# A change to a kernel

A Trainium2 kernel in raw Bass. Each change is traced through the code before it is run; then its result is given, and at the end why.

## The inputs

The reference program's inputs, by name, type and shape:

~~~text
x: float32 [4, 512, 128]
ctx_1024: float32 [4, 32, 128]
mask_BxSxS2_bf1: bool [4, 512, 32]
mask_BxS2_bf1: bool [4, 32]
mask_BxS2_ff1: float32 [4, 32]
L0_xattn_qkv_w: float32 [384, 128]
L0_xattn_qkv_b: float32 [384]
L0_xattn_sa_out_w: float32 [128, 128]
L0_xattn_sa_out_b: float32 [128]
L0_xattn_in_proj_w: float32 [384, 128]
L0_xattn_in_proj_b: float32 [384]
L0_xattn_mha_out_w: float32 [128, 128]
L0_xattn_mha_out_b: float32 [128]
L0_xattn_lin1_w: float32 [512, 128]
L0_xattn_lin1_b: float32 [512]
L0_xattn_lin2_w: float32 [128, 512]
L0_xattn_lin2_b: float32 [128]
L0_xattn_ln1_g: float32 [128]
L0_xattn_ln1_b: float32 [128]
L0_xattn_ln2_g: float32 [128]
L0_xattn_ln2_b: float32 [128]
L0_xattn_ln3_g: float32 [128]
L0_xattn_ln3_b: float32 [128]
L0_ffn_w_switch: float32 [128, 8]
L0_ffn_b_switch: float32 [8]
L0_ffn_w1: float32 [8, 128, 512]
L0_ffn_b1: float32 [8, 512]
L0_ffn_w2: float32 [8, 512, 128]
L0_ffn_b2: float32 [8, 128]
L1_xattn_Wq: float32 [128, 128]
L1_xattn_Wkv: float32 [128, 256]
L1_xattn_Wo: float32 [128, 128]
L1_ffn_slot_query: float32 [1, 16, 128]
L1_ffn_d_Wq: float32 [128, 128]
L1_ffn_d_Wk: float32 [128, 128]
L1_ffn_d_Wv: float32 [128, 128]
L1_ffn_d_Wo: float32 [128, 128]
L1_ffn_d_bq: float32 [128]
L1_ffn_d_bk: float32 [128]
L1_ffn_d_bv: float32 [128]
L1_ffn_d_bo: float32 [128]
L1_ffn_c_Wq: float32 [128, 128]
L1_ffn_c_Wk: float32 [128, 128]
L1_ffn_c_Wv: float32 [128, 128]
L1_ffn_c_Wo: float32 [128, 128]
L1_ffn_c_bq: float32 [128]
L1_ffn_c_bk: float32 [128]
L1_ffn_c_bv: float32 [128]
L1_ffn_c_bo: float32 [128]
L1_ffn_e_ln_g: float32 [16, 128]
L1_ffn_e_ln_b: float32 [16, 128]
L1_ffn_e_W1: float32 [16, 128, 512]
L1_ffn_e_b1: float32 [16, 512]
L1_ffn_e_Wg: float32 [16, 128, 512]
L1_ffn_e_bg: float32 [16, 512]
L1_ffn_e_W2: float32 [16, 512, 128]
L1_ffn_e_b2: float32 [16, 128]
L2_xattn_Wq: float32 [64, 128]
L2_xattn_Wk: float32 [64, 128]
L2_xattn_Wv: float32 [64, 128]
L2_xattn_Wout: float32 [128, 64]
L2_ffn_w_g: float32 [128, 8]
L2_ffn_c_fc: float32 [8, 128, 512]
L2_ffn_c_proj: float32 [8, 512, 128]
L3_xattn_wq: float32 [128, 128]
L3_xattn_bq: float32 [128]
L3_xattn_wk: float32 [128, 128]
L3_xattn_bk: float32 [128]
L3_xattn_wv: float32 [128, 128]
L3_xattn_bv: float32 [128]
L3_xattn_wo: float32 [128, 128]
L3_xattn_bo: float32 [128]
L3_ffn_router_w: float32 [8, 128]
L3_ffn_w1: float32 [8, 128, 256]
L3_ffn_b1: float32 [8, 256]
L3_ffn_w2: float32 [8, 256, 128]
L3_ffn_b2: float32 [8, 128]
~~~

## The kernel

This version passes the check below. Parts that the changes do not touch are left out, as marked.

~~~python
from contextlib import ExitStack
import numpy as np
import concourse.bass as bass
from concourse import mybir
ALU = mybir.AluOpType
ACT = mybir.ActivationFunctionType
AX = mybir.AxisListType
F32 = mybir.dt.float32
BF16 = mybir.dt.bfloat16
F32R = mybir.dt.float32r
U8 = mybir.dt.uint8
U32 = mybir.dt.uint32
P = 128
B = 4
S = 512
D = 128
NK = 32
C = S // P
E = 8
# ... lines 20 to 78 left out
BUSY = 14
# ... lines 80 to 92 left out
def turns(k, t):
    return sum(len(tiles_of(i)) for i in range(k)) + sum(i <= t for i in tiles_of(k))
def wavefront(make, seq, late=None, rising=None):
# ... lines 96 to 178 left out
def build(nc, ins, out):
    ctx = ExitStack()
    with ctx:
        def sb(name, shape, dt=F32):
            return ctx.enter_context(nc.sbuf_tensor(name, shape, dt))
# ... lines 184 to 186 left out
        def sem(name):
            return ctx.enter_context(nc.semaphore(name))
# ... lines 189 to 195 left out
        xT = sb("xT", [P, B, S])
        qTR = under("qTR", [P, B, S])
# ... lines 198 to 215 left out
        moe_w = sb("moe_w", [P, E, 1024])
# ... lines 217 to 231 left out
        kr = under("kr", [P, NL0])
        kr_w = sb("kr_w", [P, NL0])
# ... lines 234 to 246 left out
        rz = sb("rz", [P, S])
        ring_flat = ring[:, :, :].rearrange("p a b -> p (a b)")
        w3 = moe_w[:, 0:E // 2, :].rearrange("p a (c n) -> p (a c) n", c=2)
        w1_high = {"m2": ring_r[:, :, :].rearrange("p a b -> p (a b)")[:, 0:E * 512].rearrange("p (e n) -> p e n", e=E),
                   "m3": moe_r[:, E // 2:E // 2 + E // 4, :].rearrange("p a (c n) -> p (a c) n", c=4)}
        w1_low = {"m2": moe_r[:, :, 0:512],
                  "m3": moe_r[:, 0:E // 2, :].rearrange("p a (c n) -> p (a c) n", c=2)[:, :, 0:256]}
        VB["L3"] = ring_flat[:, E * 512:E * 512 + B * D].rearrange("p (b w) -> p b w", b=B)
        KB["L3"] = r.rearrange("p (b c) d -> p b (c d)", b=B)
# ... lines 256 to 265 left out
        kf_t = xT[:, 0, 0:2 * B * NK]
# ... lines 267 to 272 left out
        lg = sb("lg", [P, B * C, E])
        lg2 = sb("lg2", [P, B * C, E])
        ga = sb("ga", [P, B * C, E])
# ... lines 276 to 281 stand in the diff
        gm = sb("gm", [P, B * C])
        gs = sb("gs", [P, B * C])
        gate = sb("gate", [P, B * C, E])
        slot = sb("slot", [P, 2 * B * C])
        have = sb("have", [P, 2 * B * C])
# ... lines 287 to 319 left out
        hid = flat[:, 2570:7690].rearrange("p (g f n) -> p g f n", g=2, f=4)
# ... lines 321 to 324 left out
        tok_d = {"m2": nc.dram_tensor("tok2", (E * CAP2, D + 1), F32, kind="Internal").ap()}
        res_d = {"m0": nc.dram_tensor("res0", (B * S, D), F32, kind="Internal").ap(),
                 "m2": nc.dram_tensor("res2", (2 * B * S, D), F32, kind="Internal").ap()}
        ps = [ctx.enter_context(nc.psum_tensor(f"ps{i}", [P, 512], F32)) for i in range(8)]
# ... lines 329 to 345 left out
        gy_mm, gy_sb = sem("gy_mm"), sem("gy_sb")
# ... lines 347 to 355 left out
        tok_ready, turned, xT_ready = sem("tok_ready"), sem("turned"), sem("xT_ready")
# ... lines 357 to 366 left out
        h_mm, h_act, y_mm, y_used = sem("h_mm"), sem("h_act"), sem("y_mm"), sem("y_used")
        lg_mm, oh_ready, cum_mm = sem("lg_mm"), sem("oh_ready"), sem("cum_mm")
        gate_e, gate_ep, gate_ready, gT_mm, gT_sb, gb_mm = (sem(n) for n in ("gate_e", "gate_ep", "gate_ready", "gT_mm", "gT_sb", "gb_mm"))
        centred = sem("centred")
        dq_mm, qblk_ready, dv_mm, dv_sb, da_mm, att_ready = (
            sem(n) for n in ("dq_mm", "qblk_ready", "dv_mm", "dv_sb", "da_mm", "att_ready"))
# ... lines 373 to 379 stand in the diff
        def W(name):
            return sq[:, slice(*SQ_AT[name])]
        def V(name, i=0, n=None):
# ... lines 383 to 388 left out
        ident = K("ident")
        def bc(ap, shape, axes):
            for i in axes:
                ap = ap.unsqueeze(i)
            return ap.to_broadcast(shape)
        units0 = {"m0": 0, "whole": 4 * E, "m2": 4 * E + C * (B - 1)}
        done0 = {"m0": 0, "whole": E, "m2": E + B - 1}
        cols = lambda c: slice(P * c, P * c + P)
        KV = {"L0": 0, "CB": 1, "L3": 2}
# ... lines 398 to 405 left out
        def slot_unit(j):
# ... lines 407 to 409 left out
            if i < 2 * RING:
                return moe_w[:, :, :].rearrange("p a b -> p (a b)")[:, 1536 * (i - RING):1536 * (i - RING + 1)][:, at]
            if i == 2 * RING:
                return kv[:, at]
            return kr_w[:, at] if j % 3 < 2 else rz[:, :]
        EY_ALL = 2 * SE // 3 + QK
        PLACED = {"m0": dict(cap=CAP0, eg=2, ranks=1, whole=0), "m2": dict(cap=CAP2, eg=1, ranks=2, whole=1)}
        for a in PLACED.values():
            a["nb"] = a["cap"] // P
            a["n"] = E - a["whole"]
# ... lines 420 to 424 left out
        done0["last"] = done0["m2"] + PLACED["m2"]["n"] * PLACED["m2"]["nb"]
# ... lines 426 to 429 left out
        def moe_load(sp, name, w, F, done):
            for e in range(E):
# ... lines 432 to 443 stand in the diff
        @block.sync
        def _(sp):
# ... lines 446 to 453 left out
            moe_load(sp, "m0", moe_w, 512, ld_m0)
            sp.wait_ge(zeroed, 1)
            for name, a in PLACED.items():
# ... lines 457 to 479 left out
            def rows_away():
                for t in range(B):
                    sp.wait_ge(tok_ready, 4 * told(ROW_TURN) + t + 1)
                    sp.wait_ge(tok_act, 4 * ROW_SCALE + t + 1)
                    sp.dma_start(row_d[t * S:(t + 1) * S, :].rearrange("(c p) d -> p c d", p=P), xn[:, C * t:C * t + C, :]).then_inc(rows_eb_out, 16)
            def placed_traffic(name, k):
# ... lines 486 to 489 left out
                for g in range(a["groups"] if name == "m2" else 0):
                    if g >= 2:
                        sp.wait_ge(gT_s, g0 + g - 1)
                    rows = slice((a["whole"] + g) * a["gb"] * P, (a["whole"] + g + 1) * a["gb"] * P)
                    sp.dma_start(xg[:, g % 2, 0:a["gb"] * (D + 1)].rearrange("p (b d) -> p b d", d=D + 1),
                                 tok_d[name][rows, :].rearrange("(p b) d -> p b d", p=P)).then_inc(g_ld[g % 2], 16)
                for i in range(2):
                    sp.wait_ge(gy_st[i], stores(name, (a["n"] + 1 - i) // 2))
                for t in range(B):
                    if name == "m0":
                        sp.dma_start(yg0[:, C * t:C * t + C, :], res_d[name][t * S:(t + 1) * S, :].rearrange("(c p) d -> p c d", p=P)).then_inc(back[t], 16)
                    else:
                        sp.dma_start(yg[:, t, :, :, :].rearrange("p k c d -> p (k c) d"),
                                     res_d[name][2 * t * S:2 * (t + 1) * S, :].rearrange("(p a) d -> p a d", p=P)).then_inc(back[t], 16)
# ... lines 504 to 518 left out
            sp.wait_ge(gy_mm, done0["last"] + 1)
# ... lines 520 to 525 left out
        def _(pe):
# ... lines 527 to 532 left out
            def turn(src, width, affine, fold):
# ... lines 534 to 561 left out
            def project(name):
# ... lines 563 to 565 left out
                width = w.shape[1]
                def stage(t):
                    pe.wait_ge(xT_ready, turns(k, t))
                    mm(ps[2 * t + 1][0:width, :], w, xT[:, t, :], start=True, stop=True).then_inc(proj_mm, 1)
                return stage
            def out_tokens(name):
                w = wout[name]
                width = w.shape[0]
                k = n["turn"] - 1
                tok = told(k)
                def stage(t):
                    if t not in tiles_of(k):
                        pe.wait_ge(tok_ready, 4 * tok + t + 1)
                    else:
                        pe.wait_ge(xT_ready, turns(k, t))
# ... lines 581 to 586 left out
            def up(f):
                k, blk = n["turn"] - 1, n["blk"]
                n["blk"] += 1
                def stage(t):
                    if f == 0:
                        pe.wait_ge(xT_ready, turns(k, t))
# ... lines 593 to 595 left out
                    mm(ps[2 * t + 1 - f % 2][:, :], W("L0l1")[:, cols(f)], xT[:, t, :], start=True, stop=True).then_inc(blk_mm[t], 1)
# ... lines 597 to 639 left out
            def prob(name, g0):
# ... lines 641 to 644 left out
                rows = PD // a["G"]
# ... lines 646 to 659 left out
            def mix(name):
# ... lines 661 to 687 left out
            def fscore(name):
                k, R = n["turn"] - 1, ATT[name]["R"]
                n["smax"] += 1
                def stage(t):
                    pe.wait_ge(xT_ready, turns(k, t))
# ... lines 693 to 700 left out
            def fout(name):
                k = n["turn"] - 1
                def stage(t):
                    pe.wait_ge(xT_ready, turns(k, t))
# ... lines 705 to 712 left out
            def router(name):
                k = n["turn"] - 1
                n["normed"] += name == "wr2"
                def stage(t):
                    pe.wait_ge(xT_ready, turns(k, t))
# ... lines 718 to 723 left out
            def values():
                k = n["turn"] - 1
                def stage(t):
                    pe.wait_ge(xT_ready, turns(k, t))
# ... lines 728 to 807 left out
            make = dict(sum=sum_fetched, turn=turn, project=project, fuse=fuse, keys=keys, out=out_tokens, up=up, down=down, score=score, maxima=maxima, prob=prob,
                        mix=mix, fscore=fscore, fsoft=fsoft, fout=fout, router=router, values=values, dscore=dscore, dturn=dturn,
                        daverage=daverage, count=count, invert=invert, scale=scale)
            def prepare(name, keys):
# ... lines 812 to 815 left out
                kb_, vb_ = (0, 1) if name == "L3" else (6, 7)
# ... lines 817 to 824 left out
                if name == "L3":
                    pe.wait_ge(k_sb, k + 1)
                    pe.wait_ge(v_sb, k + 1)
            def fold_weights():
# ... lines 829 to 837 left out
                mm(ps[5][:, P:P + E], rz[:, 0:P], W("wr2"), start=True, stop=True).then_inc(f_mm, 1)
            def fold_values():
                for b in range(B):
                    mm(ps[3][:, cols(b)], vf_t["L1"][:, b, :, :, :].rearrange("p c h k -> p (c h k)"), W("L1o"), start=True, stop=True)
                for b in range(B):
                    last = mm(ps[4][:, cols(b)], vf_t["L2"][:, b, :, :].rearrange("p c k -> p (c k)"), wout2[:, :], start=True, stop=True)
# ... lines 844 to 852 stand in the diff
                    last = mm(o[:, (c + 1) * E:], ones[:, :], bc(oh[:, nb + c, :], [P, nb - 1 - c, E], [1]),
                              start=False, stop=c == nb - 2)
                last.then_inc(cum_mm, 1)
            def keep_busy(bank, times):
                for _ in range(times):
                    mm(bank[:, :], ones[:, :], bc(tri[:, :], [P, C, P], [1]), start=True, stop=True)
            def product(o, high, low, x_high_, x_low_):
                mm(o, high, x_high_, start=True, stop=False)
                mm(o, high, x_low_, start=False, stop=False)
# ... lines 862 to 903 stand in the diff
                    fold_weights()
                if name == "m2":
                    whole_expert(loaded)
                    pe.wait_ge(idx_ready, 2 * B + 1)
# ... lines 908 to 919 stand in the diff
                    else:
                        pe.wait_ge(r_ld[g], 16 * gb)
                    if g >= 1:
                        pe.wait_ge(gT_s, g0 + g)
                    for b in range(gb):
                        last = nc.tensor.transpose(ps[b // 4][:, cols(b % 4)], xg[:, g % 2, b * (D + 1):b * (D + 1) + D] if name == "m2" else xg0[:, g * gb + b, :], ident)
                    last.then_inc(gT_m, 1)
                    n["g"] += 1
                def hidden(i, between=None):
                    g, e = i // eg, i + a["whole"]
                    pe.wait_ge(gT_s, g0 + g + 1)
                    at = (i % eg) * a["cap"]
                    if name == "m0" and i == 0:
                        pe.wait_ge(qblk_ready, 1)
                    for f in range(4):
                        if name == "m0" and i == 0 and f == 3:
                            pe.wait_ge(f_sb, 2)
                        if name == "m2" and i == 0 and f == 2:
                            turn_group(1)
                        for j in range(a["pieces"]):
                            u = n["h"] - h0
                            if u >= 4:
                                pe.wait_ge(h_act, n["h"] - 3)
                            tokens = slice(at + j * N, at + (j + 1) * N)
                            if name == "m2":
                                high, low = w1_high[name][:, e, cols(f)], w1_low[name][:, e, cols(f)]
                                product(ps[2 + u % 4][:, 0:N], high, low, xg_high[:, g % 2, tokens], xg_low[:, g % 2, tokens])
                            else:
                                mm(ps[2 + u % 4][:, 0:N], moe_w[:, e, cols(f)], xgT[:, g % 2, tokens],
                                   start=True, stop=True).then_inc(h_mm, 1)
                            n["h"] += 1
                        if between:
                            between(f)
                    if i % eg == eg - 1 and g + 2 < a["groups"]:
                        turn_group(g + 2)
                    return n["h"]
                def results(i, units, blocks=range(nb)):
                    e = i + a["whole"]
                    pe.wait_ge(h_act, units)
                    for b in blocks:
# ... lines 960 to 965 stand in the diff
                                      start=f == 0, stop=f == 3 and bias is None)
                        if bias is not None:
                            last = mm(o, ident[0:E, e:e + 1].to_broadcast([E, P]), bias[:, :], start=False, stop=True)
                        last.then_inc(gy_mm, 1)
                turn_group(0)
                units = hidden(0)
# ... lines 972 to 974 left out
                for i in range(early):
                    nxt = hidden(i + 1) if i + 1 < a["n"] else None
                    results(i, units)
                    units = nxt
                if name == "m0":
                    fold_values()
                else:
                    between = lambda f: results(early, units, (range(0, 2), range(2, 4), range(4, nb), ())[f])
                    results(early + 1, hidden(early + 1, between))
            def mix_product(e, t, f, bank):
                product(bank, w1_high["m3"][:, e, cols(f)], w1_low["m3"][:, e, cols(f)], qTR[:, t, :], xnR[:, t, :])
                n["h"] += 1
            mix_units = []
            def first():
                def stage(t):
# ... lines 990 to 996 stand in the diff
                return stage
            make["first"] = first
            def mixture(w, F, loaded, bias):
                FC = F // P
                units = list(mix_units)
                def hidden(i):
                    e, t = divmod(i, B)
                    for f in range(FC):
                        pe.wait_ge(h_act, n["h"] - 5)
                        mix_product(e, t, f, ps[(i * FC + f) % 6][:, :])
                    return n["h"]
                def outputs(i):
                    pe.wait_ge(h_act, units[i])
                    if i >= B:
                        pe.wait_ge(y_used, B + i - 1)
                    elif i >= 2:
# ... lines 1013 to 1019 left out
                def gates_turned():
                    pe.wait_ge(gate_ready, 1)
                    pe.wait_ge(y_used, 3)
                    nc.tensor.transpose(ps[6][:, 0:P], gate[:, :, :].rearrange("p a b -> p (a b)"), ident).then_inc(gT_mm, 1)
# ... lines 1024 to 1034 left out
                pe.wait_ge(h_act, units[B - 1])
# ... lines 1036 to 1045 left out
            def slot_experts():
# ... lines 1047 to 1053 left out
                nc.tensor.transpose(ps[2][:, 0:P], hrow, ident).then_inc(slot_mm, 1)
# ... lines 1055 to 1084 left out
                nc.tensor.transpose(ps[7][:, 0:P], orow[:, :], ident).then_inc(slot_mm, 1)
# ... lines 1086 to 1089 left out
            pe.wait_ge(gy_st[1], stores("m0", PLACED["m0"]["n"] // 2))
            keep_busy(ps[2], BUSY - 4)
# ... lines 1092 to 1094 left out
            placed("m2", 1, ld_m2, None, ["L3"])
            whole_expert(ld_m2, True)
            keep_busy(ps[2], BUSY_RETURN)
# ... lines 1098 to 1100 left out
        def _(act):
            A = nc.scalar.activation
            n = dict(turn=0, proj=0, blk=0, h=0, moe=0, norm=0, scale=0, smax=0)
            def turn(src, width, affine, fold):
                k = n["turn"]
                n["turn"] += 1
                def stage(t):
                    if t not in tiles_of(k):
                        return
                    act.wait_ge(turned, turns(k, t))
                    if affine:
                        A(xT[:, t, :], ps[2 * t][:, :], ACT.Identity, bias=V("b" + affine), scale=V("g" + affine)).then_inc(xT_ready, 1)
                    elif src == "soft":
# ... lines 1114 to 1120 stand in the diff
                            A(qTR[:, t, :], ps[2 * t][:, :], ACT.Identity).then_inc(x_high, 1)
                return stage
            def project(name):
# ... lines 1124 to 1126 left out
                def stage(t):
                    act.wait_ge(proj_mm, 4 * k + t + 1)
                    A(qT[:, t, :], ps[2 * t + 1][:, :], ACT.Identity, bias=V(bias) if bias else 0.0).then_inc(proj_ready, 1)
                    if name in ("L0q", "CBq", "L3q"):
                        A(qR[:, t, :], ps[2 * t + 1][:, :], ACT.Identity,
                          bias=V(bias) if bias else 0.0).then_inc(qR_ready, 1)
                return stage
            def prob(name, g0):
# ... lines 1135 to 1138 left out
                def stage(t):
                    if name == "L3":
                        act.wait_ge(set_up, 3)
                    bias = m3c[:, t:t + 1] if name == "L3" else 0.0
                    for g in range(g0, g0 + m):
                        act.wait_ge(blk_mm[t], blk + g - g0 + 1)
                        A(big[0:RB, g, t, :], ps[2 * t + 1 - g % 2][0:RB, :], ACT.Exp, bias=bias, scale=a["scale"]).then_inc(blk_sb[t], 1)
# ... lines 1146 to 1159 left out
            def up(f):
                blk = n["blk"]
                n["blk"] += 1
                def stage(t):
                    act.wait_ge(blk_mm[t], blk + 1)
                    A(big[:, f, t, :], ps[2 * t + 1 - f % 2][:, :], ACT.Relu, bias=V("L0bl1", f)).then_inc(blk_sb[t], 1)
# ... lines 1166 to 1174 left out
            def dturn():
                def stage(t):
                    for g in range(2):
                        act.wait_ge(dp_mm[t], g + 1)
                        A(big[:, 2 + g, t, :], ps[2 * t + 1 - g][:, :], ACT.Identity).then_inc(dp_sb[t], 1)
# ... lines 1180 to 1196 left out
            def round_keys(name):
                a = ATT[name]
                if name == "CB":
                    for t in range(B):
                        act.wait_ge(kb_ready, B * KV[name] + t + 1)
                        A(KR[name][0:a["PD"], t, :], KB[name][0:a["PD"], t, :], ACT.Identity).then_inc(kr_ready, 1)
                    return
                act.wait_ge(kb_ready, B * KV[name] + B)
                A(KR[name][0:a["PD"], :, :], KB[name][0:a["PD"], :, :], ACT.Identity).then_inc(kr_ready, B)
# ... lines 1206 to 1212 left out
            def chances():
                act.wait_ge(gate_e, n["moe"] + 1)
                A(ga[:, :, :], ga[:, :, :], ACT.Exp).then_inc(gate_ep, 1)
                n["moe"] += 1
            def whole_expert(fn, tiles):
                for t in tiles:
                    if t == B - 1:
                        act.wait_ge(gy_mm, done0["last"] - PLACED["m2"]["nb"])
                    elif t >= 2:
                        act.wait_ge(gy_mm, done0["whole"] + t - 1)
                    for f in range(4):
                        act.wait_ge(h_mm, n["h"] + 1)
                        A(hid[:, t % 2, f, 0:S], ps[2 + f][:, :], fn).then_inc(h_act, 1)
                        n["h"] += 1
            def placed(name, k, fn, bias):
                a = PLACED[name]
                for i in range(a["n"]):
# ... lines 1230 to 1232 left out
                    if i >= 2 or name == "m2":
                        act.wait_ge(gy_mm, done0[name] + (a["steps"] * (i - 1) if i else -1))
                    for f in range(4):
                        for j in range(a["pieces"]):
                            u = n["h"] - units0[name]
                            act.wait_ge(h_mm, n["h"] + 1)
                            A(hid[:, i % 2, f, j * a["N"]:(j + 1) * a["N"]], ps[2 + u % 4][:, 0:a["N"]], fn,
                              bias=V(bias, e * 4 + f) if bias else 0.0).then_inc(h_act, 1)
                            n["h"] += 1
            def mix_unit(e, t, f):
                act.wait_ge(h_mm, n["h"] + 1)
                bank = ps[2 * t + f] if e == 0 else ps[(2 * (e * B + t) + f) % 6]
                A(big[:, 2 * (e % 2) + f, t, :], bank[:, :], ACT.Gelu, bias=V("m3b1", 2 * e + f)).then_inc(h_act, 1)
# ... lines 1246 to 1252 left out
            def mixture():
                for i in range(B, E * B):
                    if i == LEAD + B - 1:
                        act.wait_ge(gT_mm, 1)
                        A(gateT, ps[6][:, 0:P], ACT.Identity).then_inc(gT_sb, 1)
# ... lines 1258 to 1274 left out
            A(eu, uu, ACT.Silu).then_inc(e_silu, 1)
            act.wait_ge(e_h, 2)
            A(eg, gg, ACT.Silu).then_inc(e_silu, 1)
# ... lines 1278 to 1287 left out
        def _(dve):
# ... lines 1289 to 1359 left out
            def turn(src, width, affine, fold):
# ... lines 1361 to 1363 left out
            def score(name, u):
# ... lines 1365 to 1368 left out
                def stage(t):
# ... lines 1370 to 1372 left out
                    v.tensor_reduce(mx[:, c0:c0 + cpu, 0:H], src, AX.X, ALU.max).then_inc(s_max[t], 1)
# ... lines 1374 to 1381 left out
            def fscore(name):
                n["smax"] += 1
                smax, H = n["smax"], ATT[name]["H"]
                def stage(t):
# ... lines 1386 to 1391 left out
                    v.tensor_tensor(soft(name, t), soft(name, t), bc(top, [P, C, H, NK], [3]), ALU.subtract).then_inc(s_max[t], 1)
# ... lines 1393 to 1403 left out
            def mix(name):
# ... lines 1405 to 1422 left out
                def stage(t):
# ... lines 1424 to 1431 left out
                    v.tensor_tensor(xT[:, t, :], ps[2 * t][:, :], rz[:, :], ALU.mult).then_inc(tok_ready, 1)
# ... lines 1433 to 1518 left out
            def prepared(name):
# ... lines 1520 to 1525 left out
                o, i_ = kts[0:a["PD"], 0:B * a["nk"]], ps[kb_][0:a["PD"], 0:B * a["nk"]]
                b = {"L0": "L0bk", "L3": "L3bk", "CB": "CBbk"}.get(name)
                if b:
                    v.tensor_scalar(o, i_, V(b), None, ALU.add).then_inc(k_sb, 1)
                else:
                    v.tensor_copy(o, i_).then_inc(k_sb, 1)
                dve.wait_ge(v_mm, k + 1)
                RB, PD = a["RB"], a["PD"]
                o = vr[0:RB, :, 0:PD]
                i_ = ps[vb_][0:RB, 0:B * PD].rearrange("p (b d) -> p b d", b=B)
                b = {"L0": "L0mvb", "L3": "L3vb", "CB": "CBvb"}.get(name)
                if b:
                    v.tensor_tensor(o, i_, bc(ROW(b)[0:RB, :], [RB, B, PD], [1]), ALU.add).then_inc(v_sb, 1)
                else:
                    v.tensor_copy(o, i_).then_inc(v_sb, 1)
            def fuse():
                def stage(t):
                    if t == 0:
                        dve.wait_ge(fuse_mm, 1)
                        v.tensor_tensor(W("L0v"), ps[7][:, 0:D], ident, ALU.add).then_inc(fused, 1)
# ... lines 1546 to 1561 left out
                        v.tensor_copy(ones[:, :], K("ones"))
                return stage
            def up(f):
                if f != 1:
                    return None
                def stage(t):
                    if t == 0:
# ... lines 1569 to 1574 left out
                        v.tensor_tensor(both, both, bc(gm[:, 0:2], [P, 2, D], [2]), ALU.subtract).then_inc(centred, 1)
                return stage
            make = dict(count=count, stats=stats, scale=scale, turn=turn, score=score, maxima=maxima, fscore=fscore, fsoft=fsoft, router=router,
                        up=up, values=values, dscore=dscore, dnorm=normed, daverage=daverage, mix=mix, fuse=fuse, keys=keys, heads=heads)
# ... lines 1579 to 1608 left out
            def set_masks():
                dve.wait_ge(ld_s, 16 * (6 + 4))
                for i_ in range(2):
                    v.tensor_scalar(madd_t[:, :, 2 * i_:2 * i_ + 2, :],
                                    mask_tok[:, :, :].rearrange("p (t j i) k -> p t i j k", j=2, i=2)[:, :, i_, :, :], -1.0, BIG, ALU.add, ALU.mult)
                v.tensor_scalar(madd2[:, :, :], mask2[:, :, :], -1.0, BIG, ALU.add, ALU.mult)
                v.tensor_scalar(m3c[:, :], mask3c[:, :], -1.0, 1e4, ALU.add, ALU.mult)
                v.tensor_copy(row0_r[:, :], ident[:, 0:1])
                v.tensor_scalar(m3r[:, :, :], mask3[:, :, :], -1.0, 1e4 / ATT["L3"]["scale"], ALU.add, ALU.mult).then_inc(set_up, 1)
            def second_largest(normed=True):
                v.scalar_tensor_tensor(out=lg2[:, :, :], in0=oh[:, 0:nb, :], scalar=-BIG, in1=lg[:, :, :],
                                       op0=ALU.mult, op1=ALU.add)
                i = v.tensor_tensor(ga[:, :, :], lg[:, :, :], bc(gm[:, :], [P, nb, E], [2]), ALU.subtract)
                n["two"] += 1
                if normed:
# ... lines 1624 to 1637 stand in the diff
                g0 = 0 if name == "m0" else PLACED["m0"]["groups"]
                def group(g):
                    dve.wait_ge(gT_m, g0 + g + 1)
                    if g >= 2:
                        dve.wait_ge(h_mm, units0[name] + 4 * a["pieces"] * eg * (g - 1))
                    for j in range(0, gb_, 4):
                        m = min(4, gb_ - j)
                        piece = slice(j * P, (j + m) * P)
                        if name == "m2":
                            link(v.tensor_copy(xg_high[:, g % 2, piece], ps[j // 4][:, 0:m * P]))
                            v.tensor_tensor(xg_low[:, g % 2, piece], ps[j // 4][:, 0:m * P], xg_high[:, g % 2, piece].bitcast(F32),
                                            ALU.subtract)
                        else:
                            i = v.tensor_copy(xgT[:, g % 2, piece], ps[j // 4][:, 0:m * P])
                    if name == "m2":
                        number = xg[:, g % 2, 0:gb_ * (D + 1)].rearrange("p (b d) -> p b d", d=D + 1)[:, :, D]
                        at = 40 + (a["whole"] + g) * gb_
# ... lines 1655 to 1658 left out
                group(1)
                for i_ in range(a["n"]):
                    g = i_ // eg
# ... lines 1662 to 1670 stand in the diff
                    if name == "m0":
                        for c in range(2 * i_, 2 * i_ + 2):
                            i = v.scalar_tensor_tensor(out=x[:, c, :], in0=xn[:, c, :], scalar=drop[:, c:c + 1], in1=x[:, c, :],
                                                       op0=ALU.mult, op1=ALU.add)
                        link(i)
                    if i_ >= 2 or k:
                        dve.wait_ge(gy_st[i_ % 2], stores(name, i_ // 2))
                    for b in range(nb_):
                        q = i_ * nb_ + b
                        dve.wait_ge(gy_mm, done0[name] + q + 1)
                        v.tensor_copy(ysb[:, i_ % 2, cols(b)], ps[6 + q % 2][:, cols(0)]).then_inc(gy_sb, 1)
# ... lines 1682 to 1721 left out
            link(v.tensor_scalar(hrow, orow[:, :], mv[:, 0, 0:1], rstd[:, 0:1], ALU.subtract, ALU.mult))
# ... lines 1723 to 1741 left out
            dve.wait_ge(slot_mm, 5)
            v.tensor_copy(oT[:, :, :].rearrange("p b (k j) -> p b k j", j=4),
                          slot_cols(ps[7][:, 0:P], "b k j")[:, :, 0:QK, :]).then_inc(slot_rows, 1)
# ... lines 1745 to 1758 stand in the diff
            places(ps[1][:, E:(nb + 1) * E].rearrange("p (c e) -> p c e", e=E), slice(nb, 2 * nb), CAP2, "base2")
            link(v.tensor_tensor(lg2[:, :, :], lg2[:, :, :], ga[:, :, :], ALU.mult))
            link(v.tensor_reduce(gs[:, :], lg2[:, :, :], AX.X, ALU.add))
            link(v.reciprocal(gs[:, :], gs[:, :]))
            link(v.tensor_tensor(lg2[:, :, :], lg2[:, :, :], bc(gs[:, :], [P, nb, E], [2]), ALU.mult))
            for k in range(2):
                kk = slice(nb * k, nb * (k + 1))
# ... lines 1766 to 1777 stand in the diff
            for c in range(nb - C, nb):
                i = v.scalar_tensor_tensor(out=x[:, c, :], in0=whole_y[:, c, :], scalar=have[:, c:c + 1], in1=x[:, c, :],
                                           op0=ALU.mult, op1=ALU.add)
            link(i)
            v.tensor_tensor(b2_blocks, bc(b2m3[:, :], [P, C, D], [1]), bc(K("chunk"), [P, C, D], [2]), ALU.mult)
            wavefront(make, SEQ3, "mix")
            dve.wait_ge(lg_read, B)
            first_largest(lg[:, :, :], oh[:, 0:nb, :], slice(0, nb))
# ... lines 1786 to 1788 left out
            first_largest(lg2[:, :, :], oh[:, nb:2 * nb, :], slice(0, nb))
            dve.wait_ge(oh_ready, 2 * B + 3)
            link(v.tensor_tensor(lg2[:, :, :], oh[:, 0:nb, :], oh[:, nb:2 * nb, :], ALU.add))
            dve.wait_ge(gate_ep, 2)
            link(v.tensor_reduce(gs[:, :], ga[:, :, :], AX.X, ALU.add))
# ... lines 1794 to 1796 left out
            link(v.tensor_reduce(gs[:, :], lg2[:, :, :], AX.X, ALU.add))
# ... lines 1798 to 1806 left out
        def _(pool):
# ... lines 1808 to 1815 left out
            def rstd_of(rows, t, width, done):
                tt = slice(C * t, C * t + width)
                link(g_.tensor_scalar(rstd[0:rows, tt], mv[0:rows, tt, 1], EPS, None, ALU.add))
                g_.tensor_tensor(rstd[0:rows, tt], rstd[0:rows, tt], half[0:rows, 0:width], ALU.pow).then_inc(done, 1)
# ... lines 1820 to 1836 left out
            def turn(src, width, affine, fold):
# ... lines 1838 to 1860 left out
            def up(f):
# ... lines 1862 to 1869 left out
            def maxima(name):
                if name not in ("CB", "L3"):
                    return None
                mix, w, width, loaded = ("m2", moe_w, 512, ld_m2) if name == "CB" else ("m3", w3, 256, ld_m3)
                def stage(t):
                    if t == 0:
# ... lines 1876 to 1882 stand in the diff
                g_.tensor_tensor(w1_low[mix][:, e, :], w[:, e, 0:width], w1_high[mix][:, e, :].bitcast(F32),
                                 ALU.subtract).then_inc(split, 1)
            def fscore(name):
                if name != "L2":
                    return None
                return lambda t: split_expert("m2", moe_w, 512, E // 2 + t)
            def router(name):
                n["scale"] += name == "wr2"
# ... lines 1891 to 1897 stand in the diff
                def stage(t):
                    pool.wait_ge(oh_ready, t + 1)
                    tt = slice(C * t, C * t + C)
                    g_.tensor_tensor(named[:, tt, :, :], bc(oh[:, tt, :], [P, C, 2, E], [2]),
# ... lines 1902 to 1904 left out
            def gather():
                pool.wait_ge(rows_ready, 1)
                pool.wait_ge(rows_eb_out, 16 * B)
                for e in range(E):
                    g_.indirect_dma_start(out=xg0[:, e, :], out_offset=None, in_=row_d,
                                          in_offset=bass.IndirectOffsetOnAxis(ap=rows_at[:, e:e + 1], axis=0), bounds_check=B * S - 1,
# ... lines 1911 to 1913 left out
            def send(name, j):
                g_.indirect_dma_start(out=tok_d[name], out_offset=bass.IndirectOffsetOnAxis(ap=to_slot[:, j:j + 1], axis=0),
                                      in_=xs[:, j % (B * C), :], in_offset=None, bounds_check=E * PLACED[name]["cap"] - 1,
# ... lines 1917 to 1981 left out
            def deliver(name, seen):
                a = PLACED[name]
                for i in range(a["n"]):
                    for b in range(a["nb"]):
                        pool.wait_ge(gy_sb, done0[name] + i * a["nb"] + b + 1)
# ... lines 1987 to 2001 left out
            pool.wait_ge(turned, turns(TURNS_TO_SLOTS - 1, B - 1))
# ... lines 2003 to 2020 left out
def kernel(**inputs):
# ... lines 2022 to 2051 left out
    rows = {
# ... lines 2053 to 2085 left out
~~~

## The check

Each version is built for the chip and then run in the instruction-level simulator with its race detector on. The run must end, and the outputs must be finite and agree with the reference within bounds. A version can fail by a data race, a semaphore race, a deadlock, NaN or inf, wrong values, a read of memory that it has not written, or a refusal by the build. The simulator fills memory that was never written with NaN and refuses most reads of bytes that still belong to an earlier tile.

## Change 1, to the kernel above

~~~diff
--- before.py
+++ after.py
@@ -276,6 +276,7 @@
         gb = sb("gb", [P, 2 * B * C, E])
         gt = sb("gt", [P, B * C, E])
         oh = sb("oh", [P, 2 * B * C, E], BF16)
+        oh_sum = sb("oh_sum", [P, E], BF16)
         tri = sb("tri", [P, P], BF16)
         ones = sb("ones", [P, P], BF16)
         negmean = sb("negmean", [P, B * C])
@@ -373,7 +374,8 @@
         dmax, dnorm, dp_mm, dp_sb = (tile_sems(n) for n in ("dmax", "dnorm", "dp_mm", "dp_sb"))
         nm_ready, tok_act = sem("nm_ready"), sem("tok_act")
         kb_ready, kr_ready, b3_in, split = sem("kb_ready"), sem("kr_ready"), sem("b3_in"), sem("split")
-        x_high, x_low, low_ready = sem("x_high"), sem("x_low"), sem("low_ready")
+        x_high, x_low = sem("x_high"), sem("x_low")
+        whole_tok, whole_added = sem("whole_tok"), sem("whole_added")
         o_var, o_rstd = sem("o_var"), sem("o_rstd")
         slot_mm, slot_rows, slot_zero, e_h, e_silu, ey_use = (
             sem(n) for n in ("slot_mm", "slot_rows", "slot_zero", "e_h", "e_silu", "ey_use"))
@@ -432,12 +434,11 @@
                 sp.dma_start(w[:, e, 0:F], ins[name + "w1"][e]).then_inc(done, 16)
                 sp.dma_start(w[:, e, F:2 * F].rearrange("p (c n) -> p c n", n=D),
                              ins[name + "w2"][e].rearrange("(c p) n -> p c n", p=P)).then_inc(done, 16)
-        whole_low = kr[:, :].rearrange("p (a n) -> p a n", a=2)
         whole_y = xn
         def diagonal(j):
             if j < 24:
                 return ring_flat[:, E * 512 + B * D + P * j:E * 512 + B * D + P * (j + 1)]
-            return xT[:, B - 1, P * (j - 24):P * (j - 23)] if j < 28 else rz[:, P * (j - 28):P * (j - 27)]
+            return kr_w[:, P * (j - 24):P * (j - 23)] if j < 28 else rz[:, P * (j - 28):P * (j - 27)]
         def stores(name, experts):
             before = 0 if name == "m0" else 16 * PLACED["m0"]["nb"] * E // 2
             return before + 16 * PLACED[name]["nb"] * experts
@@ -844,9 +845,8 @@
                 last.then_inc(f_mm, 1)
             def count_second():
                 nb = B * C
-                for c in range(nb):
-                    mm(ps[1][:, 0:(nb + 1) * E], ones[:, :], bc(oh[:, c, :], [P, nb + 1, E], [1]), start=c == 0, stop=False)
                 pe.wait_ge(oh_ready, 2 * B + 1)
+                mm(ps[1][:, 0:(nb + 1) * E], ones[:, :], bc(oh_sum[:, :], [P, nb + 1, E], [1]), start=True, stop=False)
                 o = ps[1][:, E:(nb + 1) * E]
                 mm(o, tri[:, :], oh[:, nb:2 * nb, :].rearrange("p a b -> p (a b)"), start=False, stop=False)
                 for c in range(nb - 1):
@@ -862,42 +862,54 @@
                 mm(o, low, x_high_, start=False, stop=True).then_inc(h_mm, 1)
             def whole_expert(loaded, late=False):
                 pe.wait_ge(loaded, 32 * E)
-                pe.wait_ge(split, 8)
-                pe.wait_ge(x_high, B)
+                rows = n["turn"] - 1
                 def hidden(t):
-                    pe.wait_ge(low_ready, t + 1)
+                    if not late:
+                        pe.wait_ge(xT_ready, turns(rows, t))
                     for f in range(4):
                         if t >= 1:
                             pe.wait_ge(h_act, n["h"] - 3)
-                        product(ps[2 + f][:, :], w1_high["m2"][:, 0, cols(f)], w1_low["m2"][:, 0, cols(f)],
-                                qTR[:, t, :], whole_low[:, t % 2, :])
+                        mm(ps[2 + f][:, :], moe_w[:, 0, cols(f)], xT[:, t, :], start=True, stop=True).then_inc(h_mm, 1)
                         n["h"] += 1
                     return n["h"]
-                def results(t, units):
+                def results_by_dim(t, units):
                     pe.wait_ge(h_act, units)
-                    if t == B - 1:
-                        pe.wait_ge(gy_sb, done0["last"] - 1)
-                    elif t >= 2:
+                    if t >= 2:
                         pe.wait_ge(gy_sb, done0["whole"] + t - 1)
+                    for f in range(4):
+                        last = mm(ps[6 + t % 2][:, :], moe_w[:, 0, 512 + P * f:512 + P * f + P], hid[:, t % 2, f, 0:S],
+                                  start=f == 0, stop=f == 3)
+                    last.then_inc(gy_mm, 1)
+                def results_by_token(t, units):
+                    pe.wait_ge(h_act, units)
+                    pe.wait_ge(gy_sb, done0["last"] - 1)
                     for c in range(C):
                         for f in range(4):
                             last = mm(ps[6 + t % 2][:, cols(c)], hid[:, t % 2, f, cols(c)], moe_w[:, 0, 512 + P * f:512 + P * f + P],
                                       start=f == 0, stop=f == 3)
                     last.then_inc(gy_mm, 1)
                 if late:
-                    results(B - 1, hidden(B - 1))
+                    results_by_token(B - 1, hidden(B - 1))
                     return
                 units = hidden(0)
                 for t in range(B - 1):
                     nxt = hidden(t + 1) if t + 2 < B else None
-                    results(t, units)
+                    results_by_dim(t, units)
                     units = nxt
+            def whole_turned():
+                for t in range(B - 1):
+                    pe.wait_ge(gy_sb, done0["whole"] + min(t + 2, B - 1))
+                    if t >= 2:
+                        pe.wait_ge(whole_added, t - 1)
+                    for c in range(C):
+                        last = nc.tensor.transpose(ps[7 - t % 2][:, cols(c)], whole_y[:, C * t + c, :], ident)
+                    last.then_inc(whole_tok, 1)
             def placed(name, k, loaded, bias, prepares):
                 a = PLACED[name]
                 nb, gb, eg, N = a["nb"], a["gb"], a["eg"], a["N"]
                 if name == "m2":
                     pe.wait_ge(idx_ready, 2 * B)
-                    pe.wait_ge(x_high, 1)
+                    pe.wait_ge(xT_ready, turns(n["turn"] - 1, 0))
                     count_second()
                 if name == "m0":
                     mm(ps[2][:, 0:SLOTS], W("Dq"), V("sqT", 0, SLOTS), start=True, stop=True).then_inc(dq_mm, 1)
@@ -908,12 +920,13 @@
                 for att in prepares:
                     prepare(att, keys_in)
                 if name == "m2":
+                    whole_turned()
                     pe.wait_ge(sent, SENT)
                     keep_busy(ps[7], BUSY // 2 + 2)
                 g0, h0 = n["g"], n["h"]
                 pe.wait_ge(loaded, 32 * E)
                 if name == "m2":
-                    pe.wait_ge(split, 8)
+                    pe.wait_ge(split, PLACED["m2"]["n"])
                 def turn_group(g):
                     if name == "m2":
                         pe.wait_ge(g_ld[g % 2], 16 * (g // 2 + 1))
@@ -960,6 +973,8 @@
                         q = i * nb + b
                         if q >= 2 or name == "m2":
                             pe.wait_ge(gy_sb, done0[name] + q - 1)
+                        if q < 2 and name == "m2":
+                            pe.wait_ge(whole_added, B - 1)
                         o = ps[6 + q % 2][:, cols(0)]
                         for f in range(4):
                             last = mm(o, hid[:, i % 2, f, cols(b)], moe_w[:, e, 512 + P * f:512 + P * f + P],
@@ -990,7 +1005,7 @@
                     pe.wait_ge(x_low, t + 1)
                     pe.wait_ge(lg_read, t + 1)
                     if t == 0:
-                        pe.wait_ge(split, 16)
+                        pe.wait_ge(split, PLACED["m2"]["n"] + E)
                     for f in range(2):
                         mix_product(0, t, f, ps[2 * t + f][:, :])
                     mix_units.append(n["h"])
@@ -1114,7 +1129,6 @@
                         A(big[:, 0, t, 256:256 + P * width], ps[2 * t][:, 0:P * width], ACT.Identity).then_inc(xT_ready, 1)
                     elif src == "xs":
                         A(xT[:, t, :], ps[2 * t + 1][:, :], ACT.Identity).then_inc(xT_ready, 1)
-                        A(qTR[:, t, :], ps[2 * t + 1][:, :], ACT.Identity).then_inc(x_high, 1)
                     else:
                         A(xT[:, t, :], ps[2 * t][:, :], ACT.Identity).then_inc(xT_ready, 1)
                         if k == LAST_TURN:
@@ -1624,14 +1638,15 @@
                     i.then_inc(gate_e, 1)
                 else:
                     link(i)
-            def whole_low_of(t):
-                dve.wait_ge(x_high, t + 1)
-                if t >= 2:
-                    dve.wait_ge(h_mm, units0["whole"] + C * (t - 1))
-                v.tensor_tensor(whole_low[:, t % 2, :], xT[:, t, :], qTR[:, t, :].bitcast(F32), ALU.subtract).then_inc(low_ready, 1)
             def whole_out(t):
                 dve.wait_ge(gy_mm, done0["last"] + 1 if t == B - 1 else done0["whole"] + t + 1)
                 v.tensor_copy(whole_y[:, chunks(t), :], ps[6 + t % 2][:, :].rearrange("p (c d) -> p c d", c=C)).then_inc(gy_sb, 1)
+            def whole_add(t):
+                dve.wait_ge(whole_tok, t + 1)
+                for c in range(C * t, C * t + C):
+                    i = v.scalar_tensor_tensor(out=x[:, c, :], in0=ps[7 - t % 2][:, cols(c - C * t)], scalar=have[:, c:c + 1], in1=x[:, c, :],
+                                               op0=ALU.mult, op1=ALU.add)
+                i.then_inc(whole_added, 1)
             def evacuate(name, k):
                 a = PLACED[name]
                 nb_, gb_, eg = a["nb"], a["gb"], a["eg"]
@@ -1662,9 +1677,6 @@
                     if i_ % eg == eg - 1 and g + 2 < a["groups"]:
                         group(g + 2)
                     if name == "m2":
-                        for c in range((nb - C) * i_ // a["n"], (nb - C) * (i_ + 1) // a["n"]):
-                            i = v.scalar_tensor_tensor(out=x[:, c, :], in0=whole_y[:, c, :], scalar=have[:, c:c + 1], in1=x[:, c, :],
-                                                       op0=ALU.mult, op1=ALU.add)
                         for j in range(2 * nb * i_ // a["n"], 2 * nb * (i_ + 1) // a["n"]):
                             i = v.tensor_scalar(diagonal(j), ident, wgt[:, j:j + 1], None, ALU.mult)
                         link(i)
@@ -1745,14 +1757,15 @@
             prepared("CB")
             wavefront(make, SEQ2, "mix", CHOICE)
             second_largest(False)
+            with_sum = oh[:, 0:nb, :].rearrange("p c e -> p e c")
+            with nc.allow_low_precision(reason="whole numbers up to 16"):
+                v.tensor_reduce(oh_sum[:, :], with_sum, AX.X, ALU.add)
             first_largest(lg2[:, :, :], oh[:, nb:2 * nb, :], slice(0, nb))
             for t in range(B):
                 dve.wait_ge(rstd_ready[t], n["norm"])
             v.tensor_tensor(ga[:, :, :], ga[:, :, :], bc(rstd[:, :], [P, nb, E], [2]), ALU.mult).then_inc(gate_e, 1)
             dve.wait_ge(oh_ready, 2 * B + 1)
             link(v.tensor_tensor(lg2[:, :, :], oh[:, 0:nb, :], oh[:, nb:2 * nb, :], ALU.add))
-            whole_low_of(0)
-            whole_low_of(1)
             dve.wait_ge(gate_ep, 1)
             dve.wait_ge(cum_mm, 2 * B + 1)
             v.tensor_copy(first_n[:, :], ps[1][:, 0:E])
@@ -1766,12 +1779,12 @@
                 link(v.tensor_tensor(gb[:, kk, :], gb[:, kk, :], lg2[:, :, :], ALU.mult))
             link(v.tensor_reduce(wgt[:, :], gb[:, :, :], AX.X, ALU.add))
             link(v.tensor_tensor(have[:, 0:nb], gb[:, 0:nb, 0], gb[:, nb:2 * nb, 0], ALU.add))
-            whole_low_of(2)
-            whole_out(0)
-            whole_low_of(3)
-            for t in range(1, B - 1):
+            for t in range(B - 1):
                 whole_out(t)
             prepared("L3")
+            for t in range(B - 1):
+                whole_add(t)
+            dve.wait_ge(whole_added, B - 1)
             evacuate("m2", 1)
             whole_out(B - 1)
             dve.wait_ge(gy_sb, done0["last"] + 1)
@@ -1876,7 +1889,8 @@
                         pool.wait_ge(loaded, 32 * E)
                     if name == "L3" or t < 2:
                         for e in (2 * t, 2 * t + 1):
-                            split_expert(mix, w, width, e)
+                            if name == "L3" or e >= PLACED["m2"]["whole"]:
+                                split_expert(mix, w, width, e)
                 return stage
             def split_expert(mix, w, width, e):
                 link(g_.tensor_copy(w1_high[mix][:, e, :], w[:, e, 0:width]))
@@ -1891,7 +1905,7 @@
                 if name != "wr3":
                     return None
                 def stage(t):
-                    pool.wait_ge(x_high, B + t + 1)
+                    pool.wait_ge(x_high, t + 1)
                     g_.tensor_tensor(xnR[:, t, :], xT[:, t, :], qTR[:, t, :].bitcast(F32), ALU.subtract).then_inc(x_low, 1)
                 return stage
             def count(name):
~~~

### Trace

1. Hunks in order.
- `oh_sum` added: [P, 8] BF16 in SBUF.
- `low_ready` leaves; `whole_tok` and `whole_added` arrive.
- `whole_low` (over `kr`) leaves; `diagonal(24..27)` moves from `xT[:, 3]` to `kr_w[:, 0:512]`.
- `count_second`: 16 matmuls over `oh` become one over `oh_sum`, behind `oh_ready`.
- `whole_expert`: the products become plain matmuls on `moe_w[:, 0]` and `xT`; banks 2 to 5 for hidden, 6 and 7 for results, now as [D, tokens].
- `whole_turned`: transposes `whole_y` into `ps[7 - t % 2]`.
- `placed`: `x_high` wait becomes an `xT_ready` wait; `whole_turned()` goes in before `keep_busy(ps[7], ...)`; `split` wait is now 7.
- `results`: new wait `whole_added >= 3` for q < 2.
- `first`: `split` wait becomes 7 + 8 = 15.
- ACT: the `qTR` write and `x_high` increment of "xs" leave.
- DVE: `whole_low_of` leaves, `whole_add` arrives; the x update leaves `evacuate`; `with_sum` reduce added.
- Pool: split skips expert 0 of m2; the router wait on `x_high` loses B.

2. `oh_sum`. The DVE reduces `oh[:, 0:nb, :]` as "p e c" over c, giving [P, 8] with whole numbers up to 16, exact in BF16, under `allow_low_precision`. PE reads it after `pe.wait_ge(oh_ready, 2 * B + 1)`. The increment to 2B+1 comes from the second choice, traced after the reduce, on DVE's FIFO queue; its exact line is left out. The broadcast is [P, 17, 8], 136 columns in one bank. Ones times a sum equals the sum of ones times each chunk. The arithmetic holds.

3. Split counts. Maxima at t = 0 does e = 0, 1 and at t = 1 does e = 2, 3; fscore does 4 to 7. Without e = 0 that is 7, and `PLACED["m2"]["n"]` is 8 - 1 = 7. L3 adds 8, total 15. Both waits agree. Expert 0's first half is no longer overwritten by `w1_low["m2"]` (over `moe_r`), so `moe_w[:, 0, cols(f)]` keeps its fp32 weights, loaded under `pe.wait_ge(loaded, 32 * E)`.

4. `x_high`. After the "xs" increments leave, the remaining printed one is at `k == LAST_TURN`, one per t. `pool.wait_ge(x_high, t + 1)` matches that; the old `B + t + 1` had the four from "xs". No printed wait keeps the old offset.

5. The whole expert's numbers. `moe_w[:, 0, 512 + P*f : ...]` is [hidden, D] as stationary and `hid[:, t % 2, f, 0:S]` is [hidden, 512] moving, so the output is [D, 512]. `whole_out` copies it to chunks of 128 tokens, and a transpose of each chunk gives [tokens, D]. `whole_add` multiplies by `have[:, c]`, one value per token. Orientation is right. The late tile 3 uses the by-token form and feeds the old `have` update after `evacuate`, also right.

6. Is bank 3 or 5 free at `hidden(0)`? "xs" turns are read by ACT from `ps[2 * t + 1]`, that is 1, 3, 5 and 7. The old `x_high >= B` covered all; the new wait covers only t = 0. However `count_second` first waits for second-choice results of all tokens, and the router stages wait on `xT_ready` per tile. Whether that router follows the "xs" turn is in left-out lines, so this remains undecided rather than a finding.

7. `xT[:, 3]` until the late hidden: the diagonals no longer overwrite it, and `hidden(B - 1)` precedes SEQ3 in PE order. DVE reaches SEQ3 after `whole_out(B - 1)`, which waits `gy_mm >= done0["last"] + 1`. That closes it. `kr_w` held `whole_low` through its alias, as far as the names tell; other m2-time users of it are not printed.

8. `whole_turned`, run by hand with `done0["whole"] = 8`.
- t = 0: waits `gy_sb >= 10`, so `whole_out(1)` has emptied ps[7]; writes ps[7]; `whole_tok` = 1.
- t = 1: waits `gy_sb >= 11`, so `whole_out(2)` has emptied ps[6]; writes ps[6]; `whole_tok` = 2.
- t = 2: waits `whole_added >= 1`, so `whole_add(0)` has read ps[7]; writes ps[7]; `whole_tok` = 3.
No deadlock: DVE does `whole_out(0..2)`, then `prepared("L3")`, whose inputs PE issues before `whole_turned`, then `whole_add(0)`.

9. What follows on PE? The lines are `whole_turned()`, `pe.wait_ge(sent, SENT)`, `keep_busy(ps[7], BUSY // 2 + 2)`, i.e. 14 // 2 + 2 = 9 matmuls with `start=True` over all 512 columns of ps[7]. The reader of tile 2 is `whole_add(2)`: `in0=ps[7 - t % 2][:, cols(c - C * t)]`, with t = 2 giving ps[7], behind `dve.wait_ge(whole_tok, 3)`. Does PE wait for that read before `keep_busy`? The only later waits on `whole_added` are inside `results`: `if q < 2 and name == "m2": pe.wait_ge(whole_added, B - 1)`. Those come after `keep_busy`, after `turn_group(0)` and after `hidden(0)`.

10. Could `sent` carry the order? It counts Pool's row sends, which need indices. The printed `send` reads `to_slot` and `xs`, not x or `whole_added`; no printed Pool line waits on `whole_added`. Its final wait conditions are partly left out, but the slot indices are computed before `whole_out(0)` in DVE order, so the sends can finish before `whole_add` starts. Could `prepare` carry it? Its `k_sb` and `v_sb` waits for L3 come before `whole_turned`, and only prove `prepared("L3")` done, which precedes all the adds. That ordering protected `whole_out(1)` from `keep_busy` before, and does not reach `whole_add(2)`.

11. Consequence: once `sent` is met, PE's first filler matmul may write ps[7] directly after the fourth transpose of tile 2, while DVE still has four reads of that bank to do. The Trainium skill's PSUM page says that TensorE writing and VectorE reading one bank × quadrant at once is a collision error and must be ordered by semaphore. Even apart from a collision, the filler products would replace the expert's rows.

12. Remaining places. ps[6] for tile 1 is untouched by the filler, and `results` guards ps[6] and ps[7] by `whole_added >= 3`. x is updated by DVE alone in this stretch; `dve.wait_ge(whole_added, B - 1)` precedes `evacuate`. `scalar_tensor_tensor` has one PSUM tensor input, which is legal.

13. Weighing: the unordered pair is the `keep_busy(ps[7], ...)` write against the `whole_add(2)` read of ps[7]. A race detector needs only the missing order, whatever the timing; wrong x values would be its later effect. The undecided bank 3 and 5 question would be of the same kind. The forecast is a data race on PSUM bank 7.

Verdict before the run: it fails with a data race (chance of passing: 6 in 100).

### Result

The version failed with a data race.

~~~text
PsumBankConflict: PSUM bank conflict (core 0): PE WRITE(ps3) and the earlier Activation READ(ps3) both use PSUM bank 3, partitions 0-31, and nothing orders them: the earlier instruction is Activation instruction #265 and engine PE is only synchronized with Activation instructions through #264.
Prior Instruction I-3525 : ACT Activation wait:S[turned]>=50 out=[dt.float32@xT_set+512:[[2048, 128], [1, 512]]] in=[dt.float32@ps3_set:[[512, 128], [1, 512]], 0, 1, 0] func=ActivationFunctionType.Identity  update:S[xT_ready]++1
Current Instruction I-1575 :  PE Matmult out=[dt.float32@ps3_set:[[512, 128], [1, 512]]] in=[dt.float32@xT_set:[[2048, 128], [1, 512]], dt.float32@moe_w_set+128:[[8192, 128], [1, 128]]] start_tensor_calc=True stop_tensor_calc=True tile_size=(128, 128) tile_position=(0, 0)  update:S[h_mm]++1
~~~

## Trying a fix

Step 6 left this question open. The message's PE write is `hidden(0)` at f = 1 into `ps3`, and ACT #265 is the "xs" read of `ps[2 * t + 1]` at t = 1. PE's `turns(rows, t)` with t = 0 does not reach #265. The lost `x_high >= B` must return as `turns(rows, B - 1)`, which covers `ps5` too. Step 9's bank 7 pair needs `whole_added` before `keep_busy`.

~~~diff
--- before.py
+++ after.py
@@ -866,5 +866,5 @@
                 def hidden(t):
                     if not late:
-                        pe.wait_ge(xT_ready, turns(rows, t))
+                        pe.wait_ge(xT_ready, turns(rows, B - 1))
                     for f in range(4):
                         if t >= 1:
@@ -922,4 +922,5 @@
                 if name == "m2":
                     whole_turned()
+                    pe.wait_ge(whole_added, B - 1)
                     pe.wait_ge(sent, SENT)
                     keep_busy(ps[7], BUSY // 2 + 2)
~~~

PE now waits for all four "xs" copies before `hidden(0)` touches banks 2 to 5, and for all three `whole_add` increments before filling ps[7]. Neither wait should deadlock: ACT's copies need no whole-expert result, and DVE's adds need only `whole_turned` and `prepared("L3")`, both fed earlier by PE. The remaining risk is another access that the removed waits or `low_ready` ordered, perhaps around `kr_w` or a left-out line. It seems moderate. Chance of passing: 77 in 100.

The patched version read memory that it had not written, or went out of bounds.

~~~text
RuntimeError: Attempt to read data for sbuf tensor kvR (id: 35) accessed memory that's potentially conflicting with
  - kr_w (line 183, 
~~~

### A second try, on top of the first

The bank 3 fault no longer shows, so the first try's waits did their work; a fault that it hid now stops the run. A read through `kvR` meets bytes that belong to `kr_w`. The message is cut after `kr_w (line 183,`, so reader and column are not shown. The change made `kr_w[:, 0:512]` hold diagonals 24 to 27, where `evacuate("m2", 1)` writes them. Step 7 left its other users open. The old `whole_low[:, 0, :]` was last needed for tile 2, so those columns were likely reused by values kept in `kvR`. A repair needs a home idle until the rows are summed. `xT[:, B - 1]` is still wanted by the late `hidden`; `qT[:, B - 1, :]` is next written by the tile 3 projection, which likely follows that sum.

~~~diff
--- before.py
+++ after.py
@@ -439,5 +439,5 @@
             if j < 24:
                 return ring_flat[:, E * 512 + B * D + P * j:E * 512 + B * D + P * (j + 1)]
-            return kr_w[:, P * (j - 24):P * (j - 23)] if j < 28 else rz[:, P * (j - 28):P * (j - 27)]
+            return qT[:, B - 1, P * (j - 24):P * (j - 23)] if j < 28 else rz[:, P * (j - 28):P * (j - 27)]
         def stores(name, experts):
             before = 0 if name == "m0" else 16 * PLACED["m0"]["nb"] * E // 2
~~~

Four diagonals of 128 columns fill exactly the 512 columns of `qT[:, B - 1, :]`, and no new space is taken. Its last projection was consumed by PE before the whole expert, and `qTR`, likely the same bytes, no longer holds the "xs" rows. The risks are a left-out view over `qT` that is live during m2, or a `kvR` read that conflicts with an older `kr_w` write. Both rest on unprinted lines. Chance of passing: 66 in 100.

The patched version passed the check.

The run confirms the three hunks together; none was tested alone, and the patched version was not run on a chip. The waits are real order, and the diagonals got another home. `turns(rows, B - 1)` is more than `ps[2]` needs, so it gives up the overlap of `hidden(0)` with later "xs" copies. The filler now waits for the adds. The choice of `qT[:, B - 1, :]` guessed at left-out lines; the pass supports it, but names no earlier owner.

## Why change 1 failed

The deciding rule is the Trainium skill's PSUM page: two engines need a semaphore between their accesses to one bank × quadrant, whatever data they use. Before the change, `pe.wait_ge(x_high, B)` gave it: each "xs" `x_high` increment followed that tile's bank read on ACT's strict FIFO queue. On a chip an overlap raises `PSUM_COLLISION` and can give the reader wrong data.

The second fault has its own rule: columns that serve as a new home must be idle from the first write to the last read. Before the change, diagonals 24 to 27 lay in `xT[:, B - 1, :]`, free once `whole_low_of(3)` had read it. That the diagonals are the `kr_w` bytes of the cut message is inferred from the pass after they moved. Which value in `kvR` they met is in left-out lines.

The trace in hindsight. The forecast named the right kind of failure. The cause it rested on was not the reported one: step 11 chose the filler on bank 7.

Step 6 had the true pair, with "the new wait covers only t = 0", but left it "undecided rather than a finding". The message settles that doubt: the router and second-choice waits give no such order.

Steps 9 and 10 found no order between `keep_busy(ps[7], ...)` and `whole_add(2)`. No message reported that pair, since the first try closed it together with bank 3; by the printed lines it is likely real. The patched version keeps the filler on ps[7] and waits for `whole_added` first.

Step 7 noted that other users of `kr_w` "are not printed" and went on. The first try kept that placement, and its run stopped there, so the open question hid a second fault. Steps 3 and 4 hold.

To carry over. When a wait for all tiles is narrowed to one tile, list every PSUM bank the following matmuls write and find the wait that covers the last access, read or write, that each other engine made to each bank, not only the wait for the operand's data. When a value moves to another buffer, account for every user of the new bytes during its lifetime, aliases included.
